# A change to a kernel

A Trainium2 kernel in Tile. Each change is traced through the code before it is run; then its result is given, and at the end why.

## The inputs

From the reference program:

~~~python
kernel_name = 'mk_prb_d2_jaxref_r8_40acb0'
~~~

The reference program's inputs, by name, type and shape:

~~~text
L0_attn_x: float32 [4, 512, 128]
L0_attn_W_disp: float32 [128, 256]
L0_attn_W_val: float32 [128, 128]
L0_attn_rel_pos_emb: float32 [64, 16]
L0_attn_W_strain: float32 [16, 16]
L0_attn_W_pos: float32 [16, 16]
L0_attn_W_bond: float32 [16, 1]
L0_attn_W_dmg: float32 [16, 16]
L0_attn_b_dmg: float32 [16]
L0_attn_W_dmg_out: float32 [16, 1]
L0_attn_b_dmg_out: float32 [1]
L0_attn_W_cproj: float32 [128, 128]
L0_ffn_scale: float32 [128]
L0_ffn_gate_w: float32 [16, 128]
L0_ffn_gate_b: float32 [16]
L0_ffn_mlp1_w: float32 [16, 256, 128]
L0_ffn_mlp1_b: float32 [16, 256]
L0_ffn_mlp2_w: float32 [16, 128, 128]
L0_ffn_mlp2_b: float32 [16, 128]
L1_attn_w_qkv: float32 [128, 384]
L1_attn_w_out: float32 [128, 128]
L1_ffn_rw1: float32 [128, 512]
L1_ffn_rb1: float32 [512]
L1_ffn_rw2: float32 [512, 8]
L1_ffn_rb2: float32 [8]
L1_ffn_W1: float32 [8, 128, 512]
L1_ffn_b1: float32 [8, 512]
L1_ffn_W2: float32 [8, 512, 128]
L1_ffn_b2: float32 [8, 128]
~~~

## The kernel

This version passes the check below. Parts that the changes do not touch are left out, as marked.

~~~python
import math
from contextlib import ExitStack
import concourse.bass as bass
import concourse.tile as tile
# ... lines 5 to 10 stand in the diff
PSUM = bass.MemoryType.PSUM
P = 128
B, T, C = 4, 512, 128
NT = B * T // P
TPB = T // P
H = 16
BD = 16
WIN = 64
PADW = T + 4
BW = 192
# ... lines 21 to 32 stand in the diff
    for name, n in CONST_COLS.items():
        offs[name] = (at, at + n)
        at += n
    return offs, at
def shape_constants():
    import numpy as np
    p = np.arange(P)
    m = np.arange(P)
    d8 = 4 * (p // 64) + p % 4
    parts = {
        "ident": np.eye(P),
        "hmask": p[:, None] // BD == np.arange(8)[None, :],
        "mask8": np.where(np.arange(8)[None, :] < d8[:, None], MASKED, 0.0),
        "lt16": np.broadcast_to(np.tril(np.ones((E0, E0)), -1)[None], (P, E0, E0)),
# ... lines 47 to 52 stand in the diff
    )
def woven(*tracks):
    live = [[g, n, 0] for g, n in tracks]
    while live:
        t = min(live, key=lambda v: (v[2] + 1) / v[1])
        t[2] += 1
        if next(t[0], "end") == "end" or t[2] == t[1]:
            live.remove(t)
        yield
def weave(*tracks):
    for _ in woven(*tracks):
        pass
@with_exitstack
def two_layers(ctx: ExitStack, tc: tile.TileContext, w: dict, consts: bass.AP, out: bass.AP):
    nc = tc.nc
    keep = ctx.enter_context(tc.tile_pool(name="keep", bufs=1))
    small = ctx.enter_context(tc.tile_pool(name="small", bufs=2))
    ps_acc = ctx.enter_context(tc.tile_pool(name="ps_acc", bufs=1, space=PSUM))
    ps_f = ctx.enter_context(tc.tile_pool(name="ps_f", bufs=2, space=PSUM))
    dram = ctx.enter_context(tc.tile_pool(name="dram", bufs=1, space=bass.MemoryType.DRAM))
    def bank():
        return ps_f.tile([P, 512], FP, tag="f", name="bank")
    def accbank():
        return ps_acc.tile([P, 512], FP, tag="acc", name="accbank")
    x1 = keep.tile([P, NT, C], FP, name="x1")
    x_in = w["L0_attn_x"].rearrange("b (t p) c -> p b t c", p=P)
    def load_row(b):
        nc.sync.dma_start(out=x1[:, b * TPB:(b + 1) * TPB, :], in_=x_in[:, b])
    load_row(0)
    offs, ncols = const_offsets()
    cst = keep.tile([P, ncols], FP, name="cst")
    nc.scalar.dma_start(out=cst, in_=consts)
    def c_(name):
        return cst[:, offs[name][0]:offs[name][1]]
    ident = c_("ident")
    w_disp = keep.tile([C, H * BD], FP, name="w_disp")
    nc.scalar.dma_start(out=w_disp, in_=w["L0_attn_W_disp"])
    bonds = keep.tile([BD, 35], FP, name="bonds")
    nc.sync.dma_start(out=bonds[:, 0:16], in_=w["L0_attn_W_strain"])
    nc.sync.dma_start(out=bonds[:, 16:32], in_=w["L0_attn_W_dmg"])
    nc.sync.dma_start(out=bonds[:, 32:33], in_=w["L0_attn_W_bond"])
    nc.sync.dma_start(out=bonds[:, 33:34], in_=w["L0_attn_W_dmg_out"])
    nc.sync.dma_start(out=bonds[:, 34:35], in_=w["L0_attn_b_dmg"][:, None])
    b_out = keep.tile([P, 1], FP, name="b_out")
    nc.sync.dma_start(out=b_out, in_=w["L0_attn_b_dmg_out"].partition_broadcast(P))
    w_pos = keep.tile([BD, BD], FP, name="w_pos")
# ... lines 99 to 108 stand in the diff
    nc.sync.dma_start(out=b1_0, in_=w["L0_ffn_mlp1_b"])
    gate_b = keep.tile([P, E0], FP, name="gate_b")
    nc.sync.dma_start(out=gate_b, in_=w["L0_ffn_gate_b"].partition_broadcast(P))
    w_val = keep.tile([C, C], FP, name="w_val")
    nc.sync.dma_start(out=w_val, in_=w["L0_attn_W_val"])
    b2_0 = keep.tile([E0, C], FP, name="b2_0")
    nc.sync.dma_start(out=b2_0, in_=w["L0_ffn_mlp2_b"])
    for b in range(1, B):
        load_row(b)
    w_cproj = keep.tile([C, C], FP, name="w_cproj")
    nc.sync.dma_start(out=w_cproj, in_=w["L0_attn_W_cproj"])
    rw2 = keep.tile([P, 4, E1], FP, name="rw2")
# ... lines 121 to 128 stand in the diff
    nc.vector.memset(top, 0.5 * ALPHA * LIMIT)
    pst = bank()
    nc.tensor.matmul(pst[:, 0:35], c_("rep")[:BD, :], bonds, start=True, stop=True)
    brep = keep.tile([P, 35], FP, name="brep")
    nc.scalar.copy(brep, pst[:, 0:35])
    hmask = c_("hmask")
    blocks = keep.tile([P, 2, P], FP, name="blocks")
    place = keep.tile([P, 2, 35], FP, name="place")
    nc.vector.memset(place, 0.0)
    for kind in range(2):
        nc.vector.tensor_tensor(
            blocks[:, kind, :].rearrange("p (h d) -> p h d", h=8),
            brep[:, None, kind * 16:(kind + 1) * 16].to_broadcast([P, 8, 16]),
            hmask[:, :, None].to_broadcast([P, 8, 16]),
            ALU.mult,
        )
        nc.vector.tensor_scalar_mul(place[:, kind, 3:35:4], hmask, brep[:, 32 + kind:33 + kind])
    b_dmg = brep[:, 34:35]
    w_posrep = keep.tile([BD, 8, BD], FP, name="w_posrep")
    nc.vector.tensor_copy(w_posrep, w_pos[:, None, :].to_broadcast([BD, 8, BD]))
    pst = bank()
    nc.tensor.transpose(pst[:BD, 0:WIN], rel, ident[:WIN, :WIN])
    relT = keep.tile([BD, WIN], FP, name="relT")
    nc.scalar.copy(relT, pst[:BD, 0:WIN])
    pst = bank()
    nc.tensor.matmul(pst[:, 0:WIN], w_posrep.rearrange("k h d -> k (h d)"), relT, start=True, stop=True)
    posb = keep.tile([P, WIN], FP, name="posb")
    nc.scalar.copy(posb, pst[:, 0:WIN])
    def layernorm(b, dst, pin=False):
        mv = small.tile([P, TPB, 2], FP, tag="mv", name="mv")
        for i in range(TPB):
            st = small.tile([P, 6], FP, tag="st", name="st")
            ins = nc.vector.bn_stats(st, x1[:, b * TPB + i, :])
# ... lines 162 to 165 left out
        for i in range(TPB):
            nc.vector.tensor_scalar(
                dst[:, i, :], x1[:, b * TPB + i, :], mv[:, i, 0:1], rs[:, i:i + 1],
                ALU.subtract, ALU.mult,
            )
    def inv_sqrt(src, scale):
        sd = small.tile([P, TPB], FP, tag="sd", name="sd")
        nc.scalar.activation(sd, src, AF.Sqrt, bias=eps, scale=scale)
        rs = small.tile([P, TPB], FP, tag="rs", name="rs")
        nc.vector.reciprocal(rs, sd)
        return rs
    def transposed(src):
        pt = bank()
# ... lines 179 to 185 stand in the diff
        other = g[:, :, None, :].to_broadcast(shape)
        own = g[:, :, :, None].to_broadcast(shape)
        gt4 = gt.rearrange("p t (a b) -> p t a b", a=n)
        eq4 = eq.rearrange("p t (a b) -> p t a b", a=n)
        nc.vector.tensor_tensor(gt4, other, own, ALU.is_gt)
        nc.vector.tensor_tensor(eq4, other, own, ALU.is_equal)
        nc.vector.tensor_tensor(eq, eq, less[:, None, :].to_broadcast([P, TPB, n * n]), ALU.mult)
# ... lines 193 to 199 stand in the diff
        nc.scalar.activation(dst, dst, AF.Exp)
        nc.vector.tensor_tensor(dst, dst, rank, ALU.mult)
        nc.vector.tensor_reduce(mx, dst, AX.X, ALU.add)
        nc.vector.reciprocal(mx, mx)
        nc.vector.tensor_tensor(dst, dst, mx[:, :, None].to_broadcast([P, TPB, n]), ALU.mult)
    def route_rows(pool, route, n, store, scale):
        pt = bank()
        for i in range(TPB):
            nc.tensor.transpose(pt[:n, i * P:(i + 1) * P], route[:, i, :], ident)
        rT = pool.tile([n, T], FP, tag=f"rT{n}", name="rT", bufs=1)
        nc.scalar.copy(rT, pt[:n, :])
        rs = rT
        if scale != 1.0:
            rs = pool.tile([n, T], FP, tag=f"rs{n}", name="rs", bufs=1)
            nc.scalar.mul(rs, pt[:n, :], scale)
        nc.sync.dma_start(out=store, in_=rs)
        return rT
    def rows_of(b):
        return x1[:, b * TPB:(b + 1) * TPB, :].rearrange("p t c -> p (t c)")
    def add_rows(b, py):
        nc.vector.tensor_tensor(rows_of(b), rows_of(b), py, ALU.add)
    chain = ctx.enter_context(tc.tile_pool(name="chain", bufs=2))
    wp = ctx.enter_context(tc.tile_pool(name="wp", bufs=2))
    xT = keep.tile([C, B * T], FP, name="xT")
    ROW = 8 * T
# ... lines 225 to 231 stand in the diff
        nc.gpsimd.memset(va[i][:, :, 8:9], 1.0)
    def band_values(b, valn):
        o = chain.tile([P, TPB, C], FP, tag="o", name="o", bufs=1)
        for st in range(TPB):
            f = wp.tile([P, 8, P], FP, tag="f", name="f")
            for dq in range(2):
                for dd in range(4):
                    at = by_t.offset + (dq * 64 + dd) * ROW + st * P + 4 * dq + dd
                    nc.sync.dma_start(
                        out=f[dq * 64 + dd:(dq + 1) * 64:4],
                        in_=bass.AP(by_t.tensor, at, [[4 * ROW, H], [T + 8, 8], [1, P]]),
                    )
            yield
            g = wp.tile([P, H, WIN], FP, tag="g", name="g", bufs=1)
            for half in range(2):
                pt = bank()
                for i in range(4):
                    nc.tensor.transpose(pt[:, i * P:(i + 1) * P], f[:, 4 * half + i, :], ident)
                nc.scalar.copy(
                    g[:, :, 32 * half:32 * half + 32].rearrange("p h (q d) -> p q h d", d=4),
                    pt.rearrange("p (q h d) -> p q h d", h=H, d=4),
                )
            rows = by_s[st * P:(st + 1) * P, :]
            nc.sync.dma_start(out=rows.rearrange("s (h c) -> s h c", h=H)[:, :, 0:WIN], in_=g)
            v = va[st % 2]
            nc.scalar.copy(v[:, :, 0:8], valn[:, st, :].rearrange("p (h e) -> p h e", e=8))
            yield
            wbs = []
            for half in range(2):
                wb = wp.tile([P, 8, BW], FP, tag="w", name="wb")
                wbs.append(wb)
                for own in (True, False)[:1 + (st > 0)]:
                    s = st if own else st - 1
                    n = P if own else BW - P
                    at = by_s.offset + s * P * H * BW + half * 8 * BW + (0 if own else P)
# ... lines 267 to 272 left out
            for half in range(2):
                wb = wbs[half]
                for g4 in range(2 * half, 2 * half + 2):
                    for own in (True, False)[:1 + (st > 0)]:
                        for hh in range(4):
                            h = g4 * 4 + hh
                            at = acc[hh * 32:hh * 32 + 32, g4 * P:(g4 + 1) * P]
                            if own:
                                nc.tensor.matmul(
                                    at, va[st % 2][:, h, :], wb[:, h % 8, 0:P], start=True, stop=(st == 0)
                                )
                            else:
                                nc.tensor.matmul(
                                    at[:, 0:BW - P], va[(st - 1) % 2][:, h, :], wb[:, h % 8, P:BW],
                                    start=False, stop=True,
                                )
            avs = chain.tile([P, 4, P], FP, tag="avs", name="avs", bufs=1)
            nc.scalar.copy(avs.rearrange("p g t -> p (g t)"), acc)
            yield
            pt = transposed(avs)
            pt3 = pt.rearrange("p (h e) -> p h e", h=H)
            rd = small.tile([P, H, 1], FP, tag="rd0", name="rd")
            nc.vector.reciprocal(rd, pt3[:, :, 8:9])
            nc.vector.tensor_tensor(
                o[:, st, :].rearrange("p (h e) -> p h e", h=H), pt3[:, :, 0:8],
                rd.to_broadcast([P, H, 8]), ALU.mult,
            )
            yield
        pt = transposed(o)
        oT = chain.tile([C, T], FP, tag="avs", name="oT", bufs=1)
        nc.scalar.copy(oT, pt)
        yield
        py = bank()
        for t in range(TPB):
            nc.tensor.matmul(py[:, t * P:(t + 1) * P], oT[:, t * P:(t + 1) * P], w_cproj, start=True, stop=True)
# ... lines 308 to 337 stand in the diff
        for i in range(TPB):
            for c in range(4):
                nc.tensor.matmul(
                    pg[:, i * E1:(i + 1) * E1], hs[c][:, i * P:(i + 1) * P], rw2[:, c, :],
                    start=(c == 0), stop=(c == 3),
                )
        scores = small.tile([P, TPB, E1], FP, tag="scores1", name="scores1")
        nc.vector.tensor_tensor(
# ... lines 346 to 388 stand in the diff
    with ExitStack() as l0:
        prep = l0.enter_context(tc.tile_pool(name="prep", bufs=1))
        hold = l0.enter_context(tc.tile_pool(name="hold0", bufs=2))
        zp = l0.enter_context(tc.tile_pool(name="zp", bufs=4))
        lp = l0.enter_context(tc.tile_pool(name="lp", bufs=1))
        ap_ = l0.enter_context(tc.tile_pool(name="ap", bufs=2))
        fp = l0.enter_context(tc.tile_pool(name="fp", bufs=2))
        ps_l = l0.enter_context(tc.tile_pool(name="ps_l", bufs=2, space=PSUM))
        ps_g = l0.enter_context(tc.tile_pool(name="ps_g", bufs=3, space=PSUM))
# ... lines 398 to 406 left out
        merged = lp.tile([C, 2, 2, P], FP, name="merged")
        for hg in range(2):
            pt = bank()
            nc.tensor.transpose(pt[:, 0:P], w_disp[:, hg * P:(hg + 1) * P], ident)
            wdT = prep.tile([P, P], FP, tag="wdT", name="wdT")
            nc.scalar.copy(wdT, pt[:, 0:P])
            pm = bank()
            for kind in range(2):
                nc.tensor.matmul(pm[:, kind * P:(kind + 1) * P], wdT, blocks[:, kind, :], start=True, stop=True)
            nc.scalar.copy(merged[:, :, hg, :], pm[:, 0:2 * P].rearrange("p (k n) -> p k n", k=2))
        ready = {}
        def prepare(b):
            xn = prep.tile([P, TPB, C], FP, tag="xn", name="xn")
            layernorm(b, xn, b > 0)
            pt = transposed(xn)
# ... lines 422 to 440 left out
            xb = x1[:, b * TPB:(b + 1) * TPB, :]
            nc.vector.tensor_tensor(xb, xb, xn, ALU.add)
            yield
            pt = transposed(sq)
# ... lines 445 to 454 left out
            scores = small.tile([P, TPB, E0], FP, tag="scores0", name="scores0")
# ... lines 456 to 460 left out
            route = small.tile([P, TPB, E0], FP, tag="route0", name="route0")
            routes(zp, "z", scores, E0, K0, c_("lt16"), route)
            rT = route_rows(hold, route, E0, route_d[0][b], LIMIT + 1.0)
            ready[b] += [valn, tT, rT]
            yield
        def band_logits(b):
            proj = ready[b][0]
            mx = ap_.tile([P, T], FP, tag="mx", name="mx", bufs=1)
            for do in range(8):
                lo = 8 * do
                dmg = ap_.tile([P, T], FP, tag="dmg", name="dmg", bufs=1)
                for kind in (1, 0):
                    ps = ps_l.tile([P, T], FP, tag="l", name="lbank")
                    for dd in range(4):
# ... lines 475 to 480 left out
                        own = bass.AP(u.tensor, u.offset, [u.ap[0], [0, 2], [PADW, 2], [1, n]])
# ... lines 482 to 490 left out
                        with tc.high_priority(offset=4000):
                            for dq in range(2):
                                for hg in range(2):
                                    q = dq * 64 + hg * 32
                                    mm = nc.tensor.matmul(
# ... lines 496 to 517 left out
            pt = transposed(mx.rearrange("p (t c) -> p t c", t=TPB))
# ... lines 519 to 529 left out
            pt = transposed(me.rearrange("p s q h d -> p s (q h d)"))
# ... lines 531 to 542 left out
        def expert_weights(e, b):
# ... lines 544 to 547 left out
            w1 = fp.tile([P, 2, C], FP, tag="w1", name="w1", bufs=1)
            nc.sync.dma_start(out=w1, in_=w["L0_ffn_mlp1_w"][e].rearrange("(i two) h -> i two h", two=2))
            w2 = fp.tile([P, P], FP, tag="w2", name="w2", bufs=1)
# ... lines 551 to 559 left out
        def gated_experts(b):
            _, _, tT, rT = ready[b]
# ... lines 562 to 566 left out
            late = []
# ... lines 568 to 577 left out
            for e in range(E0):
                wT = ahead
                r8 = fp.tile([P, T], FP, tag="r8", name="r8")
                nc.sync.dma_start(out=r8, in_=route_d[0][b][e].partition_broadcast(P))
# ... lines 582 to 584 left out
                nc.scalar.activation(glu, pg, AF.Relu, bias=b_glu[:, e:e + 1], scale=-1.0)
                th = fp.tile([P, T], FP, tag="th", name="th")
                nc.scalar.activation(th, glu, AF.Tanh, bias=top, scale=-0.5 * ALPHA)
# ... lines 588 to 590 left out
                nc.scalar.activation(lin, pl, AF.Relu, bias=b_lin[:, e:e + 1])
                if e + 1 < E0:
                    ahead = expert_weights(e + 1, b)
                if late:
                    finish(*late)
                late = (e, wT, r8, glu, th, lin)
                yield
            finish(*late)
            add_rows(b, ya)
        preparation = prepare(0)
        for _ in range(2):
            next(preparation)
# ... lines 603 to 612 stand in the diff
        nc.tensor.transpose(pst[:, 16:32], b1_0v[:, 0, :], ident[:E0, :E0])
        nc.tensor.transpose(pst[:, 32:48], b1_0v[:, 1, :], ident[:E0, :E0])
        gbt = keep.tile([P, 3, E0], FP, name="gbt")
        nc.scalar.copy(gbt.rearrange("p a e -> p (a e)"), pst[:, 0:48])
        gate_wT, b_glu = gbt[:, 0, :], gbt[:, 1, :]
# ... lines 618 to 624 stand in the diff
                weave((logits_b, 6), (preparation, 4))
            first = [(logits_b, 30 if b else 24), (gated_b, 7)]
# ... lines 627 to 636 stand in the diff
            weave(*second)
    ctx1 = ctx.enter_context(ExitStack())
    work = ctx1.enter_context(tc.tile_pool(name="work", bufs=2))
    one = ctx1.enter_context(tc.tile_pool(name="one", bufs=1))
    ep = ctx1.enter_context(tc.tile_pool(name="ep", bufs=2))
    ps_q = ctx1.enter_context(tc.tile_pool(name="ps_q", bufs=1, space=PSUM))
    ps_a = ctx1.enter_context(tc.tile_pool(name="ps_a", bufs=1, space=PSUM))
    def abank():
        return ps_a.tile([P, T], FP, tag="a", name="abank")
    w_qkv = one.tile([C, 3 * C], FP, name="w_qkv")
    nc.sync.dma_start(out=w_qkv, in_=w["L1_attn_w_qkv"])
    w_out = one.tile([C, C], FP, name="w_out")
    nc.sync.dma_start(out=w_out, in_=w["L1_attn_w_out"])
    wqk = one.tile([C, 2, 4, 4, 32], FP, name="wqk")
    nc.gpsimd.memset(wqk, 0.0)
    for s in range(2):
        nc.vector.tensor_copy(
            wqk[:, s, :, :, 0:8].rearrange("c g h e -> c (g h) e"),
            w_qkv[:, s * C:(s + 1) * C].rearrange("c (h e) -> c h e", e=8),
# ... lines 656 to 658 left out
    for i in range(2):
        nc.gpsimd.memset(qpad[i], 0.0)
        nc.gpsimd.tensor_copy(
            kpad[i].rearrange("p g t -> p (g t)"), c_("ones8").to_broadcast([P, 4 * T])
# ... lines 663 to 671 left out
    AHEAD = 12
    def full_attention():
# ... lines 674 to 678 left out
        def in_order(mm):
            if last:
                tc.add_manual_dep(
                    mm.ins, last[-1].ins.name,
# ... lines 683 to 685 left out
            last.append(mm)
        def columns(src):
            pt = abank()
            for i in range(TPB):
                nc.tensor.transpose(pt[:, i * P:(i + 1) * P], src[:, i, :], ident)
            return pt
        def values(b):
            pv = abank()
            for i in range(TPB):
                nc.tensor.matmul(
                    pv[:, i * P:(i + 1) * P], xT[:, b * T + i * P:b * T + (i + 1) * P],
                    w_qkv[:, 2 * C:3 * C], start=True, stop=True,
                )
            nc.vector.tensor_copy(
                vaug[b % 2][:, :, :, 0:8], pv.rearrange("p (t h e) -> p t h e", t=TPB, e=8)
            )
            outs[b] = work.tile([P, TPB, C], FP, tag="o1", name="o1")
        def rows_apart(b, s):
            pd = abank()
# ... lines 705 to 711 stand in the diff
            for h in range(4):
                nc.sync.dma_start(
                    out=to[32 * h:32 * h + 8], in_=qk_d[s].rearrange("(g h e) t -> h e g t", g=4, e=8)[h]
                )
            for g in range(4):
                (q, k)[s][4 * b + g] = to[:, g, :]
        def queries(n):
            b, g = groups[n]
            pq = abank()
            nc.tensor.matmul(
                pq, wqk[:, 0, g].rearrange("c h e -> c (h e)"), xT[:, b * T:(b + 1) * T], start=True, stop=True
            )
            q[n] = work.tile([P, T], FP, tag="q", name="q")
            nc.scalar.copy(q[n], pq)
        def keys(n):
            b, g = groups[n]
            pk = abank()
            nc.tensor.matmul(
                pk, wqk[:, 1, g].rearrange("c h e -> c (h e)"), xT[:, b * T:(b + 1) * T], start=True, stop=True
            )
            k[n] = work.tile([P, T], FP, tag="k", name="k", bufs=3)
            nc.scalar.activation(k[n], pk, AF.Identity, bias=c_("ones8"))
        def with_maxima(n):
            pt = columns(nmax[n % 2].rearrange("p t h e -> p t (h e)"))
            qa[n] = work.tile([P, T], FP, tag="qa", name="qa")
            nc.vector.tensor_tensor(qa[n], pt, q[n], ALU.add)
        def weigh(n, i):
# ... lines 739 to 741 left out
            for h in range(4):
                r = 32 * h
                with tc.high_priority(offset=FIRST):
                    mm = nc.tensor.matmul(
# ... lines 746 to 748 left out
                in_order(mm)
            if i == TPB - 1:
                avs = work.tile([P, TPB, P], FP, tag="avs1", name="avs1")
                nc.scalar.copy(avs.rearrange("p t n -> p (t n)"), av[n])
                av[n] = avs
        def normalise(n):
            b, g = groups[n]
            pt = columns(av[n])
            rd = small.tile([P, TPB * 4, 1], FP, tag="rd", name="rd")
            nc.vector.reciprocal(rd, pt.rearrange("p (t h e) -> p (t h) e", t=TPB, h=4)[:, :, 8:9])
            nc.vector.tensor_tensor(
                outs[b][:, :, g * 32:(g + 1) * 32].rearrange("p t (h e) -> p t h e", h=4),
                pt.rearrange("p (t h e) -> p t h e", t=TPB, h=4)[:, :, :, 0:8],
                rd.rearrange("p (t h) x -> p t h x", t=TPB).to_broadcast([P, TPB, 4, 8]),
                ALU.mult,
            )
        def turned(b):
            oT = work.tile([C, T], FP, tag="oT1", name="oT1")
            nc.scalar.copy(oT, columns(outs[b]))
            outs[b] = oT
        def project_out(b):
            py = abank()
            for i in range(TPB):
                nc.tensor.matmul(
# ... lines 773 to 779 stand in the diff
            todo.setdefault(t, []).append((f, args))
        pairs = [(n, i, two) for n in range(len(groups)) for i in range(TPB) for two in (0, 2)]
        steps, head = [], AHEAD // 2
        for j in range(head):
            steps.append((pairs[2 * j:2 * j + 2], []))
        m_step = {j: j // 2 for j in range(AHEAD)}
        x_step = {}
        for j in range(AHEAD, len(pairs)):
            x_step[j - AHEAD] = m_step[j] = len(steps)
            n, i, two = pairs[j - AHEAD]
            steps.append(([pairs[j]], [(n, i, 2 - pairs[j][2])]))
        for j in range(len(pairs) - AHEAD, len(pairs), 2):
            x_step[j] = x_step[j + 1] = len(steps)
            steps.append(([], pairs[j:j + 2]))
        for n, (b, g) in enumerate(groups):
            t = m_step[8 * n]
            if b == 0:
                at(t - 5 if n > 1 else t - 3, queries, n)
                at(t - 3 if n > 1 else t - 2, keys, n)
            elif g == 0:
                at(t - 13, rows_apart, b, 0)
                at(t - 11, rows_apart, b, 1)
            if g == 0:
                at(t + 1, values, b)
            at(m_step[8 * n + 7] + 1, with_maxima, n)
# ... lines 805 to 811 left out
        for t in range(min(todo), max(todo) + 1):
            ms, xs = steps[t] if 0 <= t < len(steps) else ([], [])
# ... lines 814 to 816 left out
            for kind, (n, i, two) in [("m", p) for p in ms] + [("x", p) for p in xs]:
                ps = ps_q.tile([P, 2, T], FP, tag=next(tags), name="score")
                for h in range(two, two + 2):
                    r = slice(32 * h, 32 * h + 32)
                    own, seen = (q[n], k[n]) if kind == "m" else (k[n], qa[n])
                    with tc.high_priority(offset=FIRST):
                        mm = nc.tensor.matmul(
                            ps[:, h - two, :], own[r, i * P:(i + 1) * P], seen[r, :], start=True, stop=True
                        )
                    new = not work_on and h == two
                    in_order(mm)
                    if new:
                        for f in before:
                            tc.add_manual_dep(
                                mm.ins, f.ins.name,
# ... lines 832 to 834 left out
                work_on.append((kind, n, i, two, ps))
            for kind, n, i, two, ps in work_on[::-1]:
                if kind == "m":
                    with tc.high_priority(offset=FIRST):
                        freed.append(nc.vector.tensor_reduce(
                            nmax[n % 2][:, i, two:two + 2, 8:9], ps, AX.X, ALU.max, negate=True
                        ))
                else:
                    if (n, i) not in ex:
                        ex[n, i] = ep.tile([P, 4, T], FP, tag="ex", name="ex")
                    with tc.high_priority(offset=FIRST):
                        freed.append(nc.scalar.activation(ex[n, i][:, two:two + 2, :], ps, AF.Exp, scale=inv))
            for f, args in todo.get(t, []):
                f(*args)
            if t % 2:
# ... lines 850 to 867 stand in the diff
    import concourse.bacc as _bacc
    import concourse.tile as _tile
    from concourse import mybir as _mybir
    from concourse.bass_utils import run_bass_kernel_spmd as _run
    nc = _bacc.Bacc("TRN2", target_bir_lowering=False, num_devices=1)
    arrays, args = {}, {}
    for name in _INS:
# ... lines 875 to 880 stand in the diff
    ).ap()
    out = nc.dram_tensor("out_0", (B, T, C), FP, kind="ExternalOutput").ap()
    with _tile.TileContext(nc) as tc:
        two_layers(tc, args, consts, out)
    r = _run(nc, [arrays], core_ids=[0])
    return r.results[0]["out_0"]
~~~

## The check

Each version is built for the chip and then run in the instruction-level simulator with its race detector on. The run must end, and the outputs must be finite and agree with the reference within bounds. A version can fail by a data race, a semaphore race, a deadlock, NaN or inf, wrong values, a read of memory that it has not written, or a refusal by the build. The simulator fills memory that was never written with NaN and refuses most reads of bytes that still belong to an earlier tile. Tile gives a tile its slot at its first write; tiles of one tag take their slots in the order in which the code first writes them, while other ready work may be reordered; a deadlock over slots is found when the kernel is built. The race detector takes semaphore waits and drains, with what follows from them, as order. Queue order serves between TensorE's matmuls and transposes, except in the row-tile case below; on another engine it does not order a compute instruction's write after an earlier compute instruction's read, whatever the distance. It also counts as data races, when nothing orders them, two engines on one PSUM bank and 32-partition quadrant, reads included; two matmuls from different row tiles of one tiling mode into one bank and quadrant; and two Pool instructions in which different Q7 cores both read or both write the same 16 partitions, the cores being counted from each operand's start partition. A wait on an engine's compute instruction covers its earlier compute instructions. Most reads of SBUF or PSUM bytes last written under another tensor's name are refused, padding included.

## Change 1, to the kernel above

~~~diff
--- before.py
+++ after.py
@@ -5,6 +5,7 @@
 from concourse import mybir
 from concourse._compat import with_exitstack
 FP = mybir.dt.float32
+I32 = mybir.dt.int32
 AF = mybir.ActivationFunctionType
 ALU = mybir.AluOpType
 AX = mybir.AxisListType
@@ -21,12 +22,16 @@
 E0, K0 = 16, 4
 E1, K1 = 8, 2
 F1 = 512
+NS = 2 * TPB
+NB = (NS * P * K1 + E1 * (P - 1)) // P
+WX = 2 * F1 + 4 + C
 LIMIT = 7.0
 ALPHA = 1.702
 EPS = 1e-5
 MASKED = -1.0e30
 CONST_COLS = {
     "ident": 128, "hmask": 8, "mask8": 8, "lt16": 256, "lt8": 64, "ones8": 1, "rep": 128,
+    "upper": 128, "full": NB, "count": NB, "own": 1, "token": NS, "along": 128,
 }
 def const_offsets():
     at, offs = 0, {}
@@ -47,6 +52,12 @@
         "lt8": np.broadcast_to(np.tril(np.ones((E1, E1)), -1)[None], (P, E1, E1)),
         "ones8": p[:, None] % 32 == 8,
         "rep": (p[:, None] == m[None, :] % BD),
+        "upper": p[:, None] < m[None, :],
+        "full": np.broadcast_to(P * np.arange(NB)[None], (P, NB)),
+        "count": np.broadcast_to(np.arange(NB)[None], (P, NB)),
+        "own": p[:, None],
+        "token": p[:, None] + P * np.arange(NS)[None, :],
+        "along": np.broadcast_to(m[None, :], (P, P)),
     }
     return np.concatenate(
         [np.asarray(parts[k], np.float32).reshape(P, -1) for k in CONST_COLS], axis=1
@@ -99,10 +110,9 @@
     nc.sync.dma_start(out=w_pos, in_=w["L0_attn_W_pos"])
     rel = keep.tile([WIN, BD], FP, name="rel")
     nc.sync.dma_start(out=rel, in_=w["L0_attn_rel_pos_emb"])
-    rows = keep.tile([37, 128], FP, name="rows")
-    nc.sync.dma_start(out=rows[0:32, :], in_=w["L1_ffn_b1"].rearrange("e (c f) -> (e c) f", f=128))
-    nc.sync.dma_start(out=rows[32:36, :], in_=w["L1_ffn_rb1"].rearrange("(c f) -> c f", f=128))
-    nc.sync.dma_start(out=rows[36:37, :], in_=w["L0_ffn_scale"][None, :])
+    rows = keep.tile([5, 128], FP, name="rows")
+    nc.sync.dma_start(out=rows[0:4, :], in_=w["L1_ffn_rb1"].rearrange("(c f) -> c f", f=128))
+    nc.sync.dma_start(out=rows[4:5, :], in_=w["L0_ffn_scale"][None, :])
     gate_w = keep.tile([E0, C], FP, name="gate_w")
     nc.sync.dma_start(out=gate_w, in_=w["L0_ffn_gate_w"])
     b1_0 = keep.tile([E0, 256], FP, name="b1_0")
@@ -121,8 +131,6 @@
     nc.sync.dma_start(out=rw2, in_=w["L1_ffn_rw2"].rearrange("(c p) e -> p c e", p=P))
     rb2 = keep.tile([P, E1], FP, name="rb2")
     nc.sync.dma_start(out=rb2, in_=w["L1_ffn_rb2"].partition_broadcast(P))
-    b2_1 = keep.tile([E1, C], FP, name="b2_1")
-    nc.sync.dma_start(out=b2_1, in_=w["L1_ffn_b2"])
     eps = keep.tile([P, 1], FP, name="eps")
     nc.vector.memset(eps, EPS)
     top = keep.tile([P, 1], FP, name="top")
@@ -179,7 +187,7 @@
         for i in range(TPB):
             nc.tensor.transpose(pt[:, i * P:(i + 1) * P], src[:, i, :], ident)
         return pt
-    def routes(pool, tag, g, n, k, less, dst):
+    def routes(pool, tag, g, n, k, less, dst, picks=None):
         shape = [P, TPB, n, n]
         both = pool.tile([P, 2, TPB, n * n], FP, tag=tag, name="both")
         gt, eq = both[:, 0], both[:, 1]
@@ -193,7 +201,8 @@
         nc.vector.tensor_tensor(gt, gt, eq, ALU.add)
         rank = small.tile([P, TPB, n], FP, tag=f"rank{n}", name="rank")
         nc.vector.tensor_reduce(rank, gt4, AX.X, ALU.add)
-        nc.vector.tensor_scalar(rank, rank, float(k), None, ALU.is_lt)
+        rank, ranks = rank if picks is None else picks, rank
+        nc.vector.tensor_scalar(rank, ranks, float(k), None, ALU.is_lt)
         mx = small.tile([P, TPB], FP, tag="rmx", name="rmx")
         nc.vector.tensor_reduce(mx, g, AX.X, ALU.max)
         nc.vector.tensor_tensor(dst, g, mx[:, :, None].to_broadcast([P, TPB, n]), ALU.subtract)
@@ -225,7 +234,7 @@
     by_t = dram.tile([P + 1, ROW], FP, name="by_t")
     by_s = dram.tile([T, H * BW], FP, name="by_s")
     wT_all = dram.tile([E0, P, 3 * P], FP, name="wT_all")
-    route_d = [[dram.tile([n, T], FP, name=f"route{n}_{b}") for b in range(B)] for n in (E0, E1)]
+    route_d = [[dram.tile([n, T], FP, name=f"route{n}_{b}") for b in range(B)] for n in (E0,)]
     va = [keep.tile([P, H, 32], FP, name=f"va{i}") for i in range(2)]
     for i in range(2):
         nc.gpsimd.memset(va[i], 0.0)
@@ -308,30 +317,45 @@
         add_rows(b, py)
         yield
     pace = []
-    def hidden(wt, bias, b, c):
-        ph = bank()
-        mm = nc.tensor.matmul(ph, wt[:, c * P:(c + 1) * P], xT[:, b * T:(b + 1) * T], start=True, stop=True)
+    def paced(mm):
         if pace:
             tc.add_manual_dep(
                 mm.ins, pace[-1].ins.name,
                 mybir.DependencyInfo(mybir.DependencyClass.NoSync, mybir.DependencyReason.DATA),
                 reason="experts spread over the steps",
             )
-        h = chain.tile([P, T], FP, tag="h", name="h", bufs=5)
-        nc.scalar.activation(h, ph, AF.Relu, bias=bias[:, c:c + 1])
-        return h
-    def relu_experts(b):
+    class Pairs:
+        pass
+    sets, part_of = {}, {}
+    ones = keep.tile([P, P], FP, name="ones")
+    nc.gpsimd.memset(ones, 1.0)
+    xs_d = [dram.tile([NS * P, C], FP, name=f"xs{s}") for s in range(2)]
+    ys_d = [dram.tile([NB * P, C], FP, name=f"ys{s}") for s in range(2)]
+    def begin(b, pool, deep):
+        if b not in part_of:
+            made = sets[b // 2] = Pairs()
+            made.gates = chain.tile([P, NS, E1], FP, tag="gates", name="gates")
+            made.picks = chain.tile([P, NS, E1], FP, tag="picks", name="picks")
+            part_of[b] = part_of[b + 1] = made
+        own = slice(b % 2 * TPB, (b % 2 + 1) * TPB)
         xn = chain.tile([P, TPB, C], FP, tag="o", name="xn", bufs=1)
-        rw1 = chain.tile([C, F1], FP, tag="ew1", name="rw1")
+        rw1 = pool.tile([P, WX], FP, tag="wx", name="rw1", bufs=deep)[:, 0:F1]
         nc.sync.dma_start(out=rw1, in_=w["L1_ffn_rw1"])
         layernorm(b, xn)
+        nc.sync.dma_start(
+            out=xs_d[b // 2][b % 2 * T:(b % 2 + 1) * T, :].rearrange("(t p) c -> p t c", p=P), in_=xn
+        )
         yield
         pt = transposed(xn)
         nc.scalar.copy(xT[:, b * T:(b + 1) * T], pt)
         yield
         hs = []
         for c in range(4):
-            hs.append(hidden(rw1, cols[:, 32:36], b, c))
+            ph = bank()
+            paced(nc.tensor.matmul(ph, rw1[:, c * P:(c + 1) * P], xT[:, b * T:(b + 1) * T], start=True, stop=True))
+            h = chain.tile([P, T], FP, tag="h", name="h", bufs=4)
+            nc.scalar.activation(h, ph, AF.Relu, bias=cols[:, c:c + 1])
+            hs.append(h)
             if c % 2:
                 yield
         pg = bank()
@@ -346,43 +370,187 @@
             scores, pg[:, :TPB * E1].rearrange("p (t e) -> p t e", e=E1),
             rb2[:, None, :].to_broadcast([P, TPB, E1]), ALU.add,
         )
-        route = small.tile([P, TPB, E1], FP, tag="route1", name="route1")
-        routes(small, "pairs", scores, E1, K1, c_("lt8"), route)
-        yield
-        rT = route_rows(small, route, E1, route_d[1][b], 1.0)
-        py = bank()
-        nc.tensor.matmul(py, b2_1, rT, start=True, stop=True)
-        total = chain.tile([C, T], FP, tag="total", name="total", bufs=1)
-        nc.scalar.copy(total, py)
-        yield
-        old = None
-        for e in range(E1 + 1):
-            if e < E1:
-                w1 = chain.tile([C, F1], FP, tag="ew1", name="ew1")
-                nc.sync.dma_start(out=w1, in_=w["L1_ffn_W1"][e])
-                w2 = chain.tile([P, 4, C], FP, tag="ew2", name="ew2")
-                nc.sync.dma_start(out=w2, in_=w["L1_ffn_W2"][e].rearrange("(c p) d -> p c d", p=P))
-                r = chain.tile([P, T], FP, tag="r", name="r")
-                nc.sync.dma_start(out=r, in_=route_d[1][b][e].partition_broadcast(P))
-            new = []
-            if old:
-                py = bank()
+        routes(
+            small, "pairs", scores, E1, K1, c_("lt8"), part_of[b].gates[:, own, :], part_of[b].picks[:, own, :]
+        )
+        yield
+    def pairs(s, pool, deep):
+        m = sets[s]
+        shape = [P, NS, E1]
+        picks, gates = m.picks, m.gates
+        pt = bank()
+        flat = picks.rearrange("p t e -> p (t e)")
+        nc.tensor.matmul(pt[:, 0:NS * E1], c_("upper"), flat, start=True, stop=True)
+        nc.tensor.matmul(pt[:, NS * E1:2 * NS * E1], ones, flat, start=True, stop=True)
+        inside = pt[:, 0:NS * E1].rearrange("p (t e) -> p t e", e=E1)
+        pre = pool.tile([P, NS + 1, E1], FP, tag="pre", name="pre")
+        nc.vector.memset(pre[:, 0, :], 0.0)
+        for i in range(NS):
+            nc.vector.tensor_tensor(
+                pre[:, i + 1, :], pre[:, i, :], pt[:, (NS + i) * E1:(NS + i + 1) * E1], ALU.add
+            )
+        n = pre[:, NS, :]
+        t64 = pool.tile([P, E1, NS], FP, tag="t64", name="t64")
+        nc.vector.tensor_tensor(
+            t64, n[:, :, None].to_broadcast([P, E1, NS]), c_("full")[:, None, 0:NS].to_broadcast([P, E1, NS]), ALU.is_gt
+        )
+        blk = pool.tile([P, 3, E1], FP, tag="blk", name="blk")
+        nc.vector.tensor_reduce(blk[:, 0, :], t64, AX.X, ALU.add)
+        t8 = pool.tile([P, E1, E1], FP, tag="t8", name="t8")
+        nc.vector.tensor_tensor(
+            t8, c_("lt8").rearrange("p (a b) -> p a b", a=E1), blk[:, 0:1, :].to_broadcast([P, E1, E1]), ALU.mult
+        )
+        nc.vector.tensor_reduce(blk[:, 1, :], t8, AX.X, ALU.add)
+        nc.vector.tensor_tensor(blk[:, 2, :], blk[:, 1, :], blk[:, 0, :], ALU.add)
+        off = pool.tile(shape, FP, tag="off", name="off")
+        nc.vector.scalar_tensor_tensor(
+            off, blk[:, 1:2, :].to_broadcast(shape), float(P), pre[:, 0:NS, :], ALU.mult, ALU.add
+        )
+        nc.vector.scalar_tensor_tensor(off, inside, 1.0, off, ALU.add, ALU.add)
+        yield
+        far = float(2 * NB * P)
+        two = pool.tile([P, 2, NS, E1], FP, tag="two", name="two")
+        nc.vector.tensor_tensor(two[:, 0], off, picks, ALU.mult)
+        nc.vector.scalar_tensor_tensor(two[:, 1], off, far, picks, ALU.subtract, ALU.mult)
+        ends = pool.tile([P, 2, NS], FP, tag="ends", name="ends")
+        nc.vector.tensor_reduce(ends[:, 0, :], two[:, 0], AX.X, ALU.max)
+        nc.vector.tensor_reduce(ends[:, 1, :], two[:, 1], AX.X, ALU.min)
+        at = pool.tile([P, 2, NS], FP, tag="at", name="at")
+        place_ = pool.tile([P, 2, NS], I32, tag="place", name="place_")
+        for k in range(2):
+            nc.vector.tensor_scalar(
+                at[:, k, :], ends[:, k, :], (-1.0, far - 1.0)[k], float(NB * P - 1), ALU.add, ALU.min
+            )
+        nc.vector.tensor_copy(place_, at)
+        yield
+        at = at.rearrange("p k t -> p (k t)")
+        n2 = 2 * NS
+        wide = [P, n2, NB]
+        tb = chain.tile([P, T], FP, tag="h", name="tb", bufs=4)[:, 0:n2 * NB].rearrange("p (n j) -> p n j", j=NB)
+        in_blk = pool.tile([P, 2, n2], FP, tag="in_blk", name="in_blk")
+        count = c_("count")[:, None, :].to_broadcast(wide)
+        nc.vector.tensor_tensor(
+            tb, at[:, :, None].to_broadcast(wide), c_("full")[:, None, :].to_broadcast(wide), ALU.is_ge
+        )
+        nc.vector.tensor_reduce(in_blk[:, 0, :], tb, AX.X, ALU.add)
+        nc.vector.tensor_scalar(in_blk[:, 0, :], in_blk[:, 0, :], 1.0, None, ALU.subtract)
+        nc.vector.scalar_tensor_tensor(in_blk[:, 1, :], in_blk[:, 0, :], -float(P), at, ALU.mult, ALU.add)
+        nc.vector.tensor_tensor(tb, in_blk[:, 0, :, None].to_broadcast(wide), count, ALU.is_equal)
+        nc.vector.tensor_tensor(
+            tb.rearrange("p (k t) j -> p k t j", k=2), tb.rearrange("p (k t) j -> p k t j", k=2),
+            c_("token")[:, None, :, None].to_broadcast([P, 2, NS, NB]), ALU.mult,
+        )
+        pt = bank()
+        for t in range(n2):
+            if not t % 4:
+                sel = pool.tile([P, 4, P], FP, tag="sel", name="sel", bufs=2)
+                nc.vector.tensor_tensor(
+                    sel, in_blk[:, 1, t:t + 4, None].to_broadcast([P, 4, P]),
+                    c_("along")[:, None, :].to_broadcast([P, 4, P]), ALU.is_equal,
+                )
+            nc.tensor.matmul(pt[:, 0:NB], sel[:, t % 4, :], tb[:, t, :], start=(t == 0), stop=(t == n2 - 1))
+        whose = pool.tile([P, NB], I32, tag="whose", name="whose")
+        nc.vector.tensor_copy(whose, pt[:, 0:NB])
+        xs, ys = xs_d[s], ys_d[s]
+        yield
+        tj = chain.tile([P, T], FP, tag="h", name="tj", bufs=4)[:, 0:NB * E1].rearrange("p (j e) -> p j e", e=E1)
+        nc.vector.tensor_tensor(
+            tj, blk[:, 2:3, :].to_broadcast([P, NB, E1]), c_("count")[:, :, None].to_broadcast([P, NB, E1]), ALU.is_le
+        )
+        be = pool.tile([P, NB], FP, tag="be", name="be")
+        nc.vector.tensor_reduce(be, tj, AX.X, ALU.add)
+        nc.vector.tensor_scalar(be, be, float(P), float(P * (E1 - 1)), ALU.mult, ALU.min)
+        which = pool.tile([P, NB], I32, tag="which", name="which")
+        nc.vector.tensor_scalar(which, be, c_("own"), None, ALU.add)
+        nc.vector.tensor_tensor(two, two, ends[:, :, :, None].to_broadcast([P, 2, NS, E1]), ALU.is_equal)
+        nc.vector.tensor_tensor(two, two, gates[:, None].to_broadcast([P, 2, NS, E1]), ALU.mult)
+        gate = pool.tile([P, 2, NS], FP, tag="gate", name="gate")
+        nc.vector.tensor_reduce(gate, two, AX.X, ALU.add)
+        yield
+        wx, xb, xbT = {}, {}, {}
+        def fetch(to, rows, index):
+            nc.gpsimd.indirect_dma_start(
+                out=to, out_offset=None, in_=rows, in_offset=bass.IndirectOffsetOnAxis(ap=index, axis=0)
+            )
+        def weights(j):
+            wx[j] = pool.tile([P, WX], FP, tag="wx", name="wx", bufs=deep)
+            fetch(wx[j], w["pair_weights"], which[:, j:j + 1])
+        def load(g):
+            k = min(2, NB - 2 * g)
+            xb[g] = pool.tile([P, 2, C], FP, tag="xb", name="xb", bufs=2)
+            for i in range(k):
+                fetch(xb[g][:, i, :], xs[:, :], whose[:, 2 * g + i:2 * g + i + 1])
+        def turn(g):
+            k = min(2, NB - 2 * g)
+            pt = bank()
+            for i in range(k):
+                nc.tensor.transpose(pt[:, i * P:(i + 1) * P], xb[g][:, i, :], ident)
+            xbT[g] = pool.tile([C, 2 * P], FP, tag="xbT", name="xbT", bufs=2)
+            nc.scalar.copy(xbT[g][:, 0:k * P], pt[:, 0:k * P])
+        def second(j, h):
+            py = bank()
             for c in range(4):
-                if e < E1:
-                    new.append(hidden(w1, cols[:, e * 4:e * 4 + 4], b, c))
-                if pace:
-                    yield
-                if old:
-                    nc.tensor.matmul(py, old[1][:, c, :], old[0][c], start=(c == 0), stop=(c == 3))
-                yield
-            if old:
-                part = chain.tile([C, T], FP, tag="part", name="part", bufs=1)
-                nc.vector.tensor_tensor(part, py, old[2], ALU.mult)
-                nc.gpsimd.tensor_tensor(total, total, part, ALU.add)
-            old = (new, w2, r)
-        pt = transposed(total.rearrange("p (t c) -> p t c", t=TPB))
-        add_rows(b, pt)
-        yield
+                nc.tensor.matmul(
+                    py[:, 0:C], h[:, c * P:(c + 1) * P], wx[j][:, F1 + c * P:F1 + (c + 1) * P],
+                    start=(c == 0), stop=(c == 3),
+                )
+            y = pool.tile([P, C], FP, tag="y", name="y")
+            nc.vector.tensor_tensor(y, py[:, 0:C], wx[j][:, 2 * F1 + 4:WX], ALU.add)
+            nc.sync.dma_start(out=ys[j * P:(j + 1) * P, :], in_=y)
+        for j in range(deep):
+            weights(j)
+        load(0)
+        yield
+        load(1)
+        turn(0)
+        yield
+        late = None
+        for j in range(NB):
+            g = j // 2
+            if j + deep < NB:
+                weights(j + deep)
+            if j % 2 and 2 * (g + 1) < NB:
+                turn(g + 1)
+                if 2 * (g + 2) < NB:
+                    load(g + 2)
+            ph = bank()
+            for c in range(4):
+                mm = nc.tensor.matmul(
+                    ph[:, c * P:(c + 1) * P], wx[j][:, c * P:(c + 1) * P],
+                    xbT[g][:, j % 2 * P:(j % 2 + 1) * P], start=True, stop=True,
+                )
+                if not c:
+                    paced(mm)
+            h = chain.tile([P, T], FP, tag="h", name="h", bufs=4)
+            for c in range(4):
+                b1 = wx[j][:, 2 * F1 + c:2 * F1 + c + 1]
+                to = h[:, c * P:(c + 1) * P]
+                if c % 2:
+                    nc.vector.tensor_scalar(to, ph[:, c * P:(c + 1) * P], b1, 0.0, ALU.add, ALU.max)
+                else:
+                    nc.scalar.activation(to, ph[:, c * P:(c + 1) * P], AF.Relu, bias=b1)
+            yield
+            if late:
+                second(*late)
+            late = (j, h)
+            yield
+        second(*late)
+        yield
+        got = {}
+        for g in range(NS // 2 + 1):
+            if g < NS // 2:
+                got[g] = pool.tile([P, 2, 2, C], FP, tag="sel", name="got", bufs=2)
+                for i in range(2):
+                    for k in range(2):
+                        fetch(got[g][:, i, k, :], ys[:, :], place_[:, k, 2 * g + i:2 * g + i + 1])
+            if g:
+                for t in range(2 * g - 2, 2 * g):
+                    x = x1[:, s * NS + t, :]
+                    for k in range(2):
+                        nc.vector.scalar_tensor_tensor(
+                            x, got[g - 1][:, t % 2, k, :], gate[:, k, t:t + 1], x, ALU.mult, ALU.add
+                        )
+            yield
     def after(*parts):
         for p in parts:
             yield from p
@@ -603,10 +771,10 @@
         half_b_out = keep.tile([P, 1], FP, name="half_b_out")
         nc.vector.tensor_scalar_mul(half_b_out, b_out, 0.5)
         pst = bank()
-        nc.tensor.transpose(pst[:, 0:37], rows, ident[:37, :37])
-        cols = keep.tile([P, 37], FP, name="cols")
-        nc.scalar.copy(cols, pst[:, 0:37])
-        scale0 = cols[:, 36:37]
+        nc.tensor.transpose(pst[:, 0:5], rows, ident[:5, :5])
+        cols = keep.tile([P, 5], FP, name="cols")
+        nc.scalar.copy(cols, pst[:, 0:5])
+        scale0 = cols[:, 4:5]
         pst = bank()
         nc.tensor.transpose(pst[:, 0:16], gate_w, ident[:E0, :E0])
         b1_0v = b1_0.rearrange("e (i two) -> e two i", two=2)
@@ -618,7 +786,8 @@
         nc.vector.tensor_scalar(gbt[:, 1, :], gbt[:, 1, :], -1.0, LIMIT, ALU.mult, ALU.add)
         b_lin = keep.tile([P, E0], FP, name="b_lin")
         nc.vector.tensor_scalar_add(b_lin, gbt[:, 2, :], -LIMIT)
-        experts = {}
+        pq = l0.enter_context(tc.tile_pool(name="pairs0", bufs=1))
+        both = after(begin(1, pq, 2), pairs(0, pq, 2))
         for b in range(B):
             logits_b, gated_b = band_logits(b), gated_experts(b)
             if not b:
@@ -627,10 +796,13 @@
             second = [(logits_b, 37), (gated_b, 10)]
             if b:
                 first.append((band_values(b - 1, ready[b - 1][1]), 23))
-                experts[b - 1] = relu_experts(b - 1)
-                second.append((experts[b - 1], 22 if b == B - 1 else 12))
-            if b > 1:
-                first.append((experts[b - 2], 33))
+            if b == 1:
+                second.append((begin(0, pq, 2), 6))
+            if b == 2:
+                second.append((both, 18))
+            if b == 3:
+                first.append((both, 24))
+                second.append((after(both, begin(2, pq, 2)), 22))
             if b + 1 < B:
                 second.append((prepare(b + 1), 6))
             weave(*first)
@@ -705,7 +877,7 @@
             nc.tensor.matmul(
                 pd, w_qkv[:, s * C:(s + 1) * C], xT[:, b * T:(b + 1) * T], start=True, stop=True
             )
-            dense = work.tile([P, T], FP, tag="dense", name="dense")
+            dense = work.tile([P, T], FP, tag="dense", name="dense", bufs=1)
             nc.scalar.copy(dense, pd)
             nc.sync.dma_start(out=qk_d[s], in_=dense)
             to = (qpad, kpad)[s][b % 2]
@@ -773,7 +945,7 @@
                     py[:, i * P:(i + 1) * P], outs[b][:, i * P:(i + 1) * P], w_out, start=True, stop=True
                 )
             add_rows(b, py)
-            if b < B - 1:
+            if b < 2:
                 nc.sync.dma_start(out=x_out[:, b], in_=x1[:, b * TPB:(b + 1) * TPB, :])
         todo = {}
         def at(t, f, *args):
@@ -850,18 +1022,19 @@
                 for _ in range(1 + (t % 8 in (1, 7))):
                     yield
     x_out = out.rearrange("b (t p) c -> p b t c", p=P)
+    pq = ctx1.enter_context(tc.tile_pool(name="pairs1", bufs=1))
     weave(
         (full_attention(), 106),
-        (after(woven((band_values(B - 1, ready[B - 1][1]), 23), (experts[B - 2], 42)), relu_experts(B - 1)), 22 + 42 + 79 + 4),
+        (after(band_values(B - 1, ready[B - 1][1]), begin(B - 1, pq, 3), pairs(1, pq, 3)), 23 + 6 + 54 + 4),
     )
-    nc.sync.dma_start(out=x_out[:, B - 1], in_=x1[:, (B - 1) * TPB:B * TPB, :])
+    for b in range(2, B):
+        nc.sync.dma_start(out=x_out[:, b], in_=x1[:, b * TPB:(b + 1) * TPB, :])
 _INS = [
     "L0_attn_x", "L0_attn_W_disp", "L0_attn_W_val", "L0_attn_rel_pos_emb", "L0_attn_W_strain",
     "L0_attn_W_pos", "L0_attn_W_bond", "L0_attn_W_dmg", "L0_attn_b_dmg", "L0_attn_W_dmg_out",
     "L0_attn_b_dmg_out", "L0_attn_W_cproj", "L0_ffn_scale", "L0_ffn_gate_w", "L0_ffn_gate_b",
     "L0_ffn_mlp1_w", "L0_ffn_mlp1_b", "L0_ffn_mlp2_w", "L0_ffn_mlp2_b", "L1_attn_w_qkv",
-    "L1_attn_w_out", "L1_ffn_rw1", "L1_ffn_rb1", "L1_ffn_rw2", "L1_ffn_rb2", "L1_ffn_W1",
-    "L1_ffn_b1", "L1_ffn_W2", "L1_ffn_b2",
+    "L1_attn_w_out", "L1_ffn_rw1", "L1_ffn_rb1", "L1_ffn_rw2", "L1_ffn_rb2",
 ]
 def kernel(**inputs):
     import numpy as _np
@@ -875,6 +1048,14 @@
         a = _np.ascontiguousarray(inputs[name])
         arrays[f"in_{name}"] = a
         args[name] = nc.dram_tensor(f"in_{name}", a.shape, _mybir.dt.from_np(a.dtype), kind="ExternalInput").ap()
+    part = [_np.asarray(inputs[f"L1_ffn_{n}"]) for n in ("W1", "W2", "b1", "b2")]
+    arrays["pair_weights"] = _np.ascontiguousarray(_np.concatenate([
+        part[0],
+        part[1].reshape(E1, 4, P, C).transpose(0, 2, 1, 3).reshape(E1, P, F1),
+        part[2].reshape(E1, 4, P).transpose(0, 2, 1),
+        _np.broadcast_to(part[3][:, None, :], (E1, P, C)),
+    ], axis=2).reshape(E1 * P, WX))
+    args["pair_weights"] = nc.dram_tensor("pair_weights", (E1 * P, WX), FP, kind="ExternalInput").ap()
     arrays["shape_constants"] = shape_constants()
     consts = nc.dram_tensor(
         "shape_constants", arrays["shape_constants"].shape, FP, kind="ExternalInput"
~~~

### Trace

1. The diff, in order.
   - Constants: I32, NS = 8, NB, WX = 1024 + 4 + 128 = 1156, and new constant columns.
   - `rows` shrinks from 37 to 5 partitions and `b2_1` goes.
   - `routes` gains `picks`, and `route_d` keeps only the E0 list.
   - `relu_experts` is split into `begin(b, pool, deep)` and `pairs(s, pool, deep)`, which use DRAM tiles `xs_d` and `ys_d`, indirect gathers, tags `wx`, `h` (4 bufs), `sel`, `xb` and `xbT`, and PSUM from `bank()`.
   - `cols` becomes 5 wide.
   - Batch loop: the weave lists change, with counts 6, 18, 24 and 22.
   - Attention: `dense` has bufs=1, and the output is stored early only for b < 2.
   - Tail: pool `pairs1`, a new weave, and stores for batches 2 and 3.
   - Host: `pair_weights` is [1024, 1156].

2. Is NB large enough? NB = (8·128·2 + 8·127)//128 = 3064//128 = 23. The sum of ceil(n_e/128) is at most floor(3064/128) = 23. One expert holds at most 1024 tokens, so 8 blocks, which matches the 8 thresholds of `c_("full")[:, None, 0:NS]`. This holds.

3. Positions. `off` is 128·(blocks before) + earlier tiles + earlier partitions + 1, so it is at least 1. `two[:,0]` reduced by max gives the later place; `two[:,1]` holds off − 5888 for picked experts and 0 otherwise, so min gives the earlier one. The shifts by −1 and +5887 make both zero-based. The clamp is 2943, the last row of `ys` (2944 rows). All values are exact in fp32.

4. Inversion. `tb` takes 16·23 = 368 of 512 columns. The matmul over `sel` sums one token number per occupied slot and 0 for empty slots, so `whose` lies in 0..1023, inside `xs` (1024 rows). Accumulation starts at t = 0 and stops at t = 15. `which` reaches 7·128 + 127 = 1023, the last row of `pair_weights`. No gather goes out of bounds when `picks` is complete.

5. Host packing. Columns 0:512 are W1[e] by input row, 512:1024 hold W2 as (c, d), 1024:1028 are b1 by chunk and 1028:1156 are b2. The reads `F1 + c * P`, `2 * F1 + c` and `2 * F1 + 4:WX` agree. E1·P = 1024 rows.

6. Operands. `scalar_tensor_tensor(off, inside, 1.0, off, ...)` has one PSUM input. The pre-sum adds one PSUM and one SBUF operand. The gathers are on gpsimd, as indirect DMA requires, and touch SBUF and DRAM only. `got` and `sel` share a tag at 512 floats each. The SBUF total cannot be formed from the printed lines.

7. Does every generator run to its end? `woven` removes a track when `next(...)` ends or when `t[2] == t[1]`, so the second tuple entry is a hard limit on calls. Work left in a generator is then emitted only if it appears in a later weave.

8. Yields of `begin`: after the `xs_d` store (1), after the `xT` copy (2), after c = 1 and c = 3 (3, 4), after `routes` (5). All work needs 5 calls. `begin(0)` gets 6 at b = 1, so it finishes.

9. Yields of `pairs`: after `off` (1), `place_` (2), `whose` (3), `gate` (4), `load(0)` (5), `turn(0)` (6). The block loop yields twice for each of 23 blocks, 46, giving 52. `second(*late)` gives 53. The last loop runs `range(NS // 2 + 1)`, 5 trips, giving 58. So `both = after(begin(1, pq, 2), pairs(0, pq, 2))` has 5 + 58 = 63 yields.

10. Calls given. At b = 2, `second.append((both, 18))` gives calls 1 to 18. At b = 3, `first.append((both, 24))` gives 19 to 42. Then `second.append((after(both, begin(2, pq, 2)), 22))` gives 22 more. The first 21 use up yields 43 to 63 of `both`. The 22nd finds `both` ended and enters `begin(2)`, running to its first yield. Now `t[2] == t[1] == 22` and the track is dropped.

11. What exists of `begin(2)`? Its first part only: `sets[1]` is made, `rw1` is loaded, and `xn` is normalised and stored to `xs_d[1]`. Missing are `nc.scalar.copy(xT[:, b * T:(b + 1) * T], pt)` for b = 2, the hidden layer, and the `routes` call that fills `gates[:, 0:4, :]` and `picks[:, 0:4, :]`.

12. Does a later line continue it? The tail weaves `full_attention()` and `after(band_values(B - 1, ...), begin(B - 1, pq, 3), pairs(1, pq, 3))`. `begin(B - 1)` is batch 3; it finds `part_of[3]` set and writes only `own = 4:8` and `xT[:, 3T:4T]`. The `after` object holding `begin(2)` was never kept under a name. The printed batch loop drains nothing after `weave(*second)`. Nothing resumes batch 2.

13. Check of the budget convention against the old code. `relu_experts` without pacing has 4 + 1 + 1 + 9·4 + 1 = 43 yields, and batch 0 had 12 + 33 = 45 calls. Counts were therefore real call budgets, and they covered the work. Here 68 calls are needed and 64 are given.

14. Readers of the missing bytes. `values(2)` and `rows_apart(2, ...)` read `xT[:, 2T:3T]`, a keep tile whose columns for batch 2 have no writer in the printed code. In `pairs(1)`, `flat = picks...` feeds `nc.tensor.matmul(pt[:, 0:NS * E1], c_("upper"), flat, ...)`, and columns 0:32 of `flat` are unwritten under this tile's name. `picks` has tag bufs=2 and this is its second tile; with no writer for them, those bytes hold no value of this tile.

15. Tail budget: `band_values` shows 4 yields per trip plus 2, that is 18, with a possible fifth per trip in left-out lines, giving 22. 22 + 5 + 58 = 85, under the 87 allowed. `pairs(1)` is thus emitted in full and does read `picks`.

16. Remaining places. `x_out` for b < 2 follows the adds of `pairs(0)`, which completes at call 63 before the tail. `cols[:, 0:4]` and `cols[:, 4:5]` match the 5 rows. `dense` with one buffer only waits for its store.

17. Weighing. The truncated `begin(2)` follows from counts alone and is certain on every schedule. It is expected to show as a read of never-written memory, either `xT` for batch 2 or the first half of `picks`. If such a read were let through, NaN would follow in the output. No earlier build refusal or deadlock follows from the printed lines.

Verdict before the run: it reads memory that it has not written, or goes out of bounds (chance of passing: 5 in 100).

### Result

The version read memory that it had not written, or went out of bounds.

~~~text
RuntimeError: Attempt to read data for sbuf tensor picks_6260 (id: 1031) accessed memory that's partially uninitialized
~~~

## Trying a fix

Steps 10, 11 and 14 found it: `picks_6260`, "partially uninitialized", fits the second pair's `picks`, half filled because the limit 22 drops `begin(2)` after one call. This repair supplies 21 calls for `both` plus five for `begin(2)`: at least 26, inside the batch loop.

~~~diff
--- before.py
+++ after.py
@@ -803,5 +803,5 @@
             if b == 3:
                 first.append((both, 24))
-                second.append((after(both, begin(2, pq, 2)), 22))
+                second.append((after(both, begin(2, pq, 2)), 27))
             if b + 1 < B:
                 second.append((prepare(b + 1), 6))
~~~

With 27 calls, `both` ends and all five parts of `begin(2)` are emitted, so `xT` for batch 2 and the first half of `picks` and `gates` have writers before the tail. No tile or tag is added, but `rw1` and four `h` tiles now live through this weave, and its order shifts. The main risk is a value error or race in the tail's gathers that the unwritten read hid; the call counts leave little doubt otherwise. Chance of passing: 86 in 100.

The patched version passed the check.

The run confirms that 27 calls emit the whole of `begin(2)`. It does not show the `xT` gap separately, and the patched version was not run on a chip. The patch cures the fault and gives up no part of the change. The sum is 18 + 24 + 27 = 69 calls for the 68 needed. By the call counts, five more calls at the earlier entries of `both` would also let `begin(2)` finish; that was not run. The errors feared in the tail's gathers did not appear.

## Why change 1 failed

The rule that decides comes from the code: `woven` drops a track at `t[2] == t[1]`, so a count is a hard limit on calls. Before the change, `experts[B - 2]` was kept under a name and resumed in the tail with 42 more calls. A chip would be harmed too, since the failing version never computes batch 2's routing or its `xT` columns, whatever those bytes hold (not run).

The trace in hindsight. Steps 7 to 12 decided it: hard call limits, the yield counts, the calls given, and no printed line that resumes `begin(2)`. The result settles step 17's open choice between `xT` and `picks`: the reported read is of `picks`. Step 15 rested partly on left-out lines for a possible fifth yield per trip of `band_values`; its bound of 22 + 5 + 58 = 85 lies within 87 with or without that yield, and the patched version passed with that limit unchanged.

To carry over. When a change rewrites generators that a weave drives with fixed call counts, count each generator's yields and compare the sum over all its weaves with the calls given, above all where the last weave holds the only reference to it.
